# A change to a kernel

A Trainium2 kernel in raw Bass. Each change is traced through the code before it is run; then its result is given, and at the end why.

## The inputs

From the reference program:

~~~python
kernel_name = 'mk_metaformer_d1_conv_nchw512_r4_1ee51f'
~~~

The reference program's inputs, by name, type and shape:

~~~text
x: float32 [16, 128, 16, 16]
L0_conv_w_pw1: float32 [256, 128]
L0_conv_w_pw2: float32 [128, 256]
L0_conv_star_scale: float32 [1]
L0_conv_star_bias: float32 [1]
L0_conv_rw_fc1_w: float32 [64, 128, 1, 1]
L0_conv_rw_fc1_b: float32 [64]
L0_conv_rw_conv_w: float32 [64, 64, 1, 1]
L0_conv_rw_conv_b: float32 [64]
L0_conv_rw_fc2_w: float32 [1024, 64, 1, 1]
L0_conv_rw_fc2_b: float32 [1024]
L0_conv_sp_fc1_w: float32 [64, 128, 3, 3]
L0_conv_sp_fc1_b: float32 [64]
L0_conv_sp_fc2_w: float32 [1024, 64, 3, 3]
L0_conv_sp_fc2_b: float32 [1024]
L0_conv_complex_weights: float32 [16, 9, 4, 2]
L0_conv_spatial_weights: float32 [16, 16, 4]
L0_ffn_gate_w: float32 [8, 128]
L0_ffn_w1: float32 [8, 384, 128]
L0_ffn_w3: float32 [8, 384, 128]
L0_ffn_w2: float32 [8, 128, 384]
~~~

## The kernel

This version passes the check below. Parts that the changes do not touch are left out, as marked.

~~~python
from contextlib import ExitStack
import numpy as np
import concourse.bass as bass
from concourse import mybir
ALU = mybir.AluOpType
ACT = mybir.ActivationFunctionType
AX = mybir.AxisListType
F32 = mybir.dt.float32
F32R = mybir.dt.float32r
I32 = mybir.dt.int32
U32 = mybir.dt.uint32
F16 = mybir.dt.float16
ds = bass.ds
P = 128
DIM = 128
MED = 2 * DIM
NF = 4
SIZE = 16
FS = SIZE // 2 + 1
PIX = SIZE * SIZE
BATCH = 16
PAIRS = BATCH // 2
HALF = 64
TAPS = 9
PAD = SIZE + 2
NTOK = BATCH * PIX
TILES = NTOK // P
E = 8
HID = 384
HC = HID // P
SLOT_TILES = 2 * TILES + E
BUFS = 8
AHEAD = 5
X_CHUNKS = (0, 4, 12, 20, TILES)
GROUPS = 4
GCOLS = 2 * TILES // GROUPS
LN_C_EPS = 1e-6
LN_T_EPS = 1e-5
def fourier_tables():
# ... lines 40 to 44 left out
    def at(ky, kx):
        return (ky % SIZE) * FS + kx
    for par in range(2):
# ... lines 48 to 52 left out
        for n, (ky, kx) in enumerate(full):
# ... lines 54 to 59 left out
            if kx in (0, 8):
                terms = [(at(ky, kx), 0.5, 0.5), (at(-ky, kx), 0.5, -0.5)]
            else:
                terms = [(at(ky, kx), 1.0, 1.0)]
            for b, cr, ci in terms:
# ... lines 65 to 68 left out
        for n, (ky, kx) in enumerate(real):
            row = (len(full) + n) if n < 2 else (64 + len(full) + n - 2)
            cs = np.cos((2 * np.pi / SIZE) * (ky * h + kx * w)).ravel()
            forward[par, :, row] = cs
            inverse[par, row] = cs / PIX
            sel[0, 0, at(ky, kx), par, row] = 1.0
    inverse = np.concatenate([inverse, inverse * np.array([1.0, -1.0])[:, None, None]], axis=2)
    sel = sel.transpose(2, 0, 1, 3, 4).reshape(SIZE * FS, 2, 4, P)
    return (forward.transpose(1, 0, 2).astype(np.float32), inverse.transpose(1, 0, 2).astype(np.float32),
            np.ascontiguousarray(sel.astype(np.float32)))
def wait_done(eng, sem, count):
    if isinstance(count, int) and count <= 0:
        return
    eng.wait_ge(sem, count)
def wait_apart(eng, sem, count):
    if not isinstance(count, int):
        count = eng.to_reg(count)
        eng.wait_ge(sem, 1)
    wait_done(eng, sem, count)
def pair_loop(eng, step):
    step(0, 0)
    step(1, 1)
    with eng.Fori(1, PAIRS // 2 - 1) as n:
        for u in range(2):
            step(n * 2 + u, u)
    step(PAIRS - 2, 0)
    step(PAIRS - 1, 1)
def filter_loop(eng, step):
    for i in range(3):
        step(i, i % 2)
    with eng.Fori(1, PAIRS // 2 - 1) as n:
        for k in range(2):
            step(n * 2 + 1 + k, 1 - k)
    step(PAIRS - 1, 1)
def tile_loop(eng, step):
    for b in range(BUFS):
        step(b, b)
    with eng.Fori(1, SLOT_TILES // BUFS - 1) as n:
        for b in range(BUFS):
            step(n * BUFS + b, b)
    for b in range(BUFS):
        step(SLOT_TILES - BUFS + b, b)
def first(i):
    return isinstance(i, int) and i == 0
def last(i, n):
    return isinstance(i, int) and i == n - 1
def deferred(i):
    return isinstance(i, int) and i >= PAIRS - 2
def flat(ap):
    return ap.rearrange("p a n -> p (a n)")
def metaformer(nc, io):
    with ExitStack() as ctx:
        def sb(name, shape, dt=F32):
            return ctx.enter_context(nc.sbuf_tensor(name, shape, dt))
        tn_dram = nc.dram_tensor("tn_dram", (NTOK, DIM), F32).ap()
        y_dram = nc.dram_tensor("y_dram", (2 * NTOK + SLOT_TILES * P, DIM), F32).ap()
# ... lines 125 to 148 left out
        T = sb("T", [P, TILES, DIM])
        mix = sb("mix", [P, 2, TILES])
        idx_gather = sb("idx_gather", [P, SLOT_TILES], U32)
        idx_scatter = sb("idx_scatter", [P, SLOT_TILES], U32)
        tile_experts = sb("tile_experts", [1, SLOT_TILES // BUFS], I32)
        logits = sb("logits", [P, TILES, E])
        st6 = sb("st6", [P, 2, 4, 6])
# ... lines 156 to 164 left out
        rows = sb("rows", [P, 3, PAIRS, SIZE])
        tap_sum = sb("tap_sum", [P, 3, 3, PAIRS])
        tap_k = sb("tap_k", [P, 5, P])
        rw_k = sb("rw_k", [P, P])
        lg = sb("lg", [P, 2, NF, 2, BATCH])
        lmax = sb("lmax", [P, 2, 32])
        lsum = sb("lsum", [P, 2, 32])
        r_hl = sb("r_hl", [P, 2, 2, P], F32R)
        RS = sb("RS", [P, 2, 2, PAIRS, P], F32R)
        q_i32 = sb("q_i32", [P, 2 * TILES], I32)
        q_i32b = sb("q_i32b", [P, 2 * TILES], I32)
        q_e32 = sb("q_e32", [P, E], I32)
        spec = sb("spec", [P, 2, PAIRS, 512])
        shared = sb("shared", [P, 7680])
        rw2 = sb("rw2", [P, NF * MED])
        idx_g = [sb(f"idx_g{u}", [P, 4], U32) for u in range(2)]
        idx_s = [sb(f"idx_s{u}", [P, 4], U32) for u in range(2)]
        with nc.sbuf_tensor("star", [P, 2, PAIRS, 512], F32) as star, nc.sbuf_tensor("buf", [P, 8, 512], F32) as buf:
            pass
        w_lo = sb("w_lo", [P, 8192], F32R)
        w3_hi = sb("w3_hi", [P, E * HID], F32R)
        xgt_hl = sb("xgt_hl", [P, 2, 2, P], F32R)
        relu_x, sq_x = buf[:, 0:2, :], buf[:, 2:4, :]
        fold = [[buf[:, 4 + 2 * u + e, :] for e in range(2)] for u in range(2)]
        vt_c = [[buf[:, 2 * u + m, :] for m in range(2)] for u in range(2)]
        tnt = [buf[:, 4, :], buf[:, 5, :]]
        sp2 = shared[:, 0:5 * NF * MED].rearrange("p (t n) -> p t n", t=5)
        sel, sel_b = spec[:, 0, PAIRS - 2:PAIRS, :], spec[0:SIZE * FS - P, 1, PAIRS - 2:PAIRS, :]
        def area(tensor, first_col):
            at = [first_col]
            def take(n):
                a = tensor[:, at[0]:at[0] + n]
                at[0] += n
                assert at[0] <= tensor.shape[1]
                return a
            return take
# ... lines 201 to 231 left out
        ff = area(shared[:, :], 0)
        xg, yo = ([ff(P) for _ in range(BUFS)] for _ in range(2))
        xgt = [[xgt_hl[:, u, h] for h in range(2)] for u in range(2)]
        silu, hid, hidt = ([ff(HID), ff(HID)] for _ in range(3))
        w1_hl = (RS[:].rearrange("p c g b m -> p (c g b m)")[:, 0:E * HID], w_lo[:, 0:E * HID])
        w3_hl = (w3_hi[:, :], w_lo[:, E * HID:2 * E * HID])
        cc = area(star_area, 0)
        ya, yb = ([cc(512) for _ in range(4)] for _ in range(2))
        bank = [ctx.enter_context(nc.psum_tensor(f"bank{n}", [P, 512], F32)) for n in range(8)]
        ps_tr, ps_r, ps_pw, ps_x, ps_conv = bank[0], bank[1], bank[2:4], bank[4:6], bank[6:8]
        ps_w, ps_v, ps_y = bank[0:3], (bank[3:5], bank[5:7]), bank[7]
        ps_tot, ps_rank, ps_idx = bank[0], bank[1], bank[2]
        p_x, p_y, p_h1, p_h3, p_ht = bank[0], bank[1], bank[2:4], bank[4:6], bank[6:8]
        S = {n: ctx.enter_context(nc.semaphore(n)) for n in (
            "ident_in consts_in tab_in x_in0 x_in1 x_in2 x_in3 route_in w1_in w3_in w2_in w_hi w_lo pad_zero coef_zero mhalf_set coef_ps "
            "coef_hi coef_lo coef_in a_stats a_aggr a_eps a_rstd a_norm a_tr a_xc a_xp a_pw a_conv a_rw1 a_relu_s "
            "a_relu_r a_rw2 a_rsum a_rows a_relu a_sq a_star a_fold a_dft a_spec r_cols r_full r_taps r_mm "
            "r_log r_max r_sub r_exp r_sum r_rec r_norm r_tr r_hi r_lo r_rows b_w b_sw b_p b_cross b_u b_y "
            "b_vt b_vts b_w2 b_t b_stats b_aggr b_eps b_rstd b_norm b_tn0 b_tn1 b_tr b_tnt "
            "b_gate b_logit q_iota q_tri q_dve q_ready q_exp_done q_count q_ranks q_oh_tile q_oh_ready q_oh_used q_idx_done "
            "q_tables g_idx s_idx f_tr f_xh f_xt f_h f_silu f_act f_ht f_hts f_y f_ys "
            "c_in0 c_in1 c_in2 c_in3 rs_zero k_zero w_zero r_cat c_sum c_done out_sent").split()}
        S.update({f"{n}{b}": ctx.enter_context(nc.semaphore(f"{n}{b}")) for n in ("g_x", "y_out") for b in range(BUFS)})
        def star_at(j, i):
            return flat(star[:, j, ds(i, 1), :])
        def spec_at(lo, hi, e, i):
            return flat(spec[lo:hi, e, ds(i, 1), :])
        def tokens(i):
            return T[:, ds(i * 4, 4), :]
        def routing_rows(eng, kind):
            eng.wait_ge(S["r_hi"], 1)
            eng.wait_ge(S["r_lo"], 1)
            eng.wait_ge(S["rs_zero"], 1)
            for r in range(4):
                row = 16 * (1 - kind) + 4 * r
                eng.dma_start(RS[row:row + 4].rearrange("f c g b m -> f (c g b) m").bitcast(F32),
                              r_hl[:, r % 2, kind, :].bitcast(F32)).then_inc(S["r_rows"], 16)
        CONSTS = 16 * 14
        block = ctx.enter_context(nc.Block())
        @block.sync
        def _(sp):
            x_tiles = io["x"].rearrange("(t p) c -> p t c", p=P)
            consts = ((), ((wp1, "wp1"), (sp1, "sp1")), ((fwd, "fwd"),), ())
            for c in range(4):
                for dst, name in consts[c]:
                    sp.dma_start(dst[:], io[name]).then_inc(S["consts_in"], 16)
                t = X_CHUNKS[c]
                sp.dma_start(T[:, t:X_CHUNKS[c + 1], :], x_tiles[:, t:X_CHUNKS[c + 1], :]).then_inc(S[f"x_in{c}"], 16)
            for dst, name in ((inv, "inv"), (wp2, "wp2"), (route_b, "route_b"),
                              (sw_rows, "sw_rows"), (cw_a, "cw_a"), (cw_b, "cw_b")):
                sp.dma_start(dst[:], io[name]).then_inc(S["tab_in"], 16)
            sp.wait_ge(S["w_zero"], 3)
            sp.dma_start(gate[:, 0:E], io["gate"]).then_inc(S["tab_in"], 16)
            sp.dma_start(sel, io["sel_a"]).then_inc(S["tab_in"], 16)
            sp.dma_start(sel_b, io["sel_b"]).then_inc(S["tab_in"], 16)
            sp.dma_start(sp2[0:HALF, 0:5], io["sp2_even"]).then_inc(S["route_in"], 16)
            sp.dma_start(sp2[HALF:P, 0:4], io["sp2_odd"]).then_inc(S["route_in"], 16)
            for g in range(2):
                sp.dma_start(rw2[HALF * g:HALF * g + HALF], io["rw2"]).then_inc(S["route_in"], 16)
            sp.wait_ge(S["coef_zero"], 1)
            sp.wait_ge(S["coef_hi"], 2)
            sp.wait_ge(S["coef_lo"], 2)
            for r in range(4):
                sp.dma_start(coef[4 * r:4 * r + 4, 0:4, :].bitcast(F32), coef_hl[:, r // 2, 0:4 * P].rearrange(
                    "f (c k) -> f c k", c=4).bitcast(F32)).then_inc(S["coef_in"], 16)
                sp.dma_start(coef[16 + 4 * r:20 + 4 * r, 4:6, :].bitcast(F32), coef_hl[:, r // 2, 4 * P:4 * P + PIX].rearrange(
                    "f (c k) -> f c k", c=2).bitcast(F32)).then_inc(S["coef_in"], 16)
            routing_rows(sp, 0)
            def store_tn(i, u):
                sp.wait_ge(S["b_norm"], i + 1)
                sp.dma_start(tn_dram[ds(i * (4 * P), 4 * P), :].rearrange("(q p) d -> p q d", p=P),
                             xn[:, u, :, :]).then_inc(S[f"b_tn{u}"], 16)
            pair_loop(sp, store_tn)
            sp.wait_ge(S["b_u"], 2 * PAIRS)
            sp.dma_start(w1s, io["w1"]).then_inc(S["w1_in"], 16)
            sp.dma_start(w3s, io["w3"]).then_inc(S["w3_in"], 16)
            sp.wait_ge(S["b_cross"], 2 * PAIRS)
            sp.dma_start(w2s, io["w2"]).then_inc(S["w2_in"], 16)
            for b in range(BUFS):
                sp.wait_ge(S[f"y_out{b}"], 16 * (SLOT_TILES // BUFS))
            y_tok = y_dram[0:2 * NTOK, :].rearrange("(k t p) d -> k p t d", k=2, p=P)
            for i in range(PAIRS):
                u = i % 4
                wait_done(sp, S["c_done"], i - 3)
                sp.dma_start(ya[u].rearrange("p (t d) -> p t d", t=4), y_tok[0, :, 4 * i:4 * i + 4, :])\
                    .then_inc(S[f"c_in{u}"], 16)
                sp.dma_start(yb[u].rearrange("p (t d) -> p t d", t=4), y_tok[1, :, 4 * i:4 * i + 4, :])\
                    .then_inc(S[f"c_in{u}"], 16)
        @block.gpsimd
        def _(pool):
# ... lines 322 to 330 left out
            pool.affine_select(out=tri[:, :], in_=tri[:, :], compare_op=ALU.is_gt, fill=0.0, base=0,
                               pattern=[[1, P]], channel_multiplier=-1).then_inc(S["q_tri"], 1)
            pool.memset(RS[:].rearrange("p c g b m -> p (c g b m)").bitcast(F32), 0.0).then_inc(S["rs_zero"], 1)
            pool.memset(tap_k[:].rearrange("p t b -> p (t b)"), 0.0).then_inc(S["k_zero"], 1)
            pool.memset(rw_k[:, :], 0.0).then_inc(S["k_zero"], 1)
            pool.wait_ge(S["mhalf_set"], 1)
            def inv_std(aggr, added, done, eps, i, u):
                wait_apart(pool, S[aggr], i + 1)
                pool.tensor_scalar(var_eps[:, u, :], mv[:, u, :, 1], eps, None, ALU.add).then_inc(S[added], 1)
                wait_apart(pool, S[added], i + 1)
                pool.tensor_tensor(rstd[:, u, :], var_eps[:, u, :], mhalf[:, :], ALU.pow).then_inc(S[done], 1)
            def border(i, u):
                wait_apart(pool, S["a_xc"], i + 1)
                wait_done(pool, S["a_conv"], i - 1)
                pool.tensor_copy(xp[:, u, :, 1:SIZE + 1, 1:SIZE + 1],
                                 xc[:, u, :].rearrange("p (g a b) -> p g a b", g=2, a=SIZE)).then_inc(S["a_xp"], 1)
            def fold_rows(i, u):
                pool.wait_ge(S["a_star"], i * 2 + 2)
                wait_done(pool, S["a_dft"], i * 2 - 2)
                pool.tensor_tensor(fold[u][0], star_at(0, i), star_at(1, i), ALU.add).then_inc(S["a_fold"], 1)
                pool.tensor_tensor(fold[u][1], star_at(0, i), star_at(1, i), ALU.subtract)\
                    .then_inc(S["a_fold"], 1)
            def phase_a(i, u):
                if not last(i, PAIRS):
                    inv_std("a_aggr", "a_eps", "a_rstd", LN_C_EPS, i + 1, 1 - u)
                if not deferred(i):
                    fold_rows(i, u)
                if not last(i, PAIRS):
                    border(i + 1, 1 - u)
            inv_std("a_aggr", "a_eps", "a_rstd", LN_C_EPS, 0, 0)
            pool.wait_ge(S["pad_zero"], 1)
            border(0, 0)
            pair_loop(pool, phase_a)
            fold_rows(PAIRS - 2, 0)
            fold_rows(PAIRS - 1, 1)
            pool.wait_ge(S["a_conv"], PAIRS)
            pool.wait_ge(S["r_taps"], 2)
            for ap, pat, base, cm in (
                    (q_rev.rearrange("p (t e) -> p t e", e=E), [[0, TILES], [-1, E]], E, 0),
                    (id_row, [[P, GCOLS]], 1, 1),
                    (slot_row, [[1, P], [0, GCOLS]], 0, 0),
                    (tile_row, [[1, SLOT_TILES], [0, GCOLS]], 0, 0),
                    (q_offset.rearrange("p (g j) -> p g j", g=GROUPS), [[GCOLS * P, GROUPS], [0, SLOT_TILES]], 0, 0),
                    (q_trash, [[P, SLOT_TILES]], 2 * NTOK + 1, 1),
                    (q_jtok.rearrange("p (e j) -> p e j", e=E), [[0, E], [P, SLOT_TILES]], 0, 0)):
                pool.iota(ap, pat, base=base, channel_multiplier=cm,
                          allow_small_or_imprecise_dtypes=True).then_inc(S["q_iota"], 1)
            pool.memset(q_one, 1.0).then_inc(S["q_iota"], 1)
            for b in range(BUFS):
                pool.memset(q_power[:, b::BUFS], float(E ** b)).then_inc(S["q_iota"], 1)
            def spatial(i, u):
                for j in range(2):
                    pool.wait_ge(S["b_sw"], i * 2 + j + 1)
                    wait_done(pool, S["b_vt"], i * 2 - 2)
                    pool.tensor_tensor(u_c[u][j], star_at(j, i), sw_c[j], ALU.mult).then_inc(S["b_u"], 1)
            def spectral(i, u):
                for e in range(2):
                    pool.wait_ge(S["b_cross"], i * 2 + e + 1)
                    wait_done(pool, S["b_vt"], i * 2 - 2)
                    pool.tensor_tensor(y_c[u][e], prod[e], cross[e], ALU.add).then_inc(S["b_y"], 1)
            def phase_b(i, u):
                if not last(i, PAIRS):
                    spatial(i + 1, 1 - u)
                if not first(i):
                    inv_std("b_aggr", "b_eps", "b_rstd", LN_T_EPS, i - 1, 1 - u)
                if not last(i, PAIRS):
                    spectral(i + 1, 1 - u)
            spatial(0, 0)
            spectral(0, 0)
            filter_loop(pool, phase_b)
            inv_std("b_aggr", "b_eps", "b_rstd", LN_T_EPS, PAIRS - 1, 1)
            for n, (w, hl) in enumerate(((w1s, w1_hl), (w3s, w3_hl))):
                pool.wait_ge(S["w_hi"], n + 1)
                pool.tensor_tensor(hl[1], w, hl[0].bitcast(F32), ALU.subtract).then_inc(S["w_lo"], 1)
            pool.wait_ge(S["q_tables"], 1)
            for u in range(2):
                pool.wait_ge(S[f"b_tn{u}"], 16 * (PAIRS // 2))
            def gather(j, b):
                quad, col = b // 4, b % 4
                wait_apart(pool, S["f_tr"], j - BUFS + 1 if col else j - 4)
                if col == 0:
                    pool.tensor_copy(idx_g[quad][:, :], idx_gather[:, ds(j, 4)]).then_inc(S["g_idx"], 4)
                    wait_apart(pool, S["g_idx"], j + 4)
                pool.indirect_dma_start(xg[b], None, tn_dram, bass.IndirectOffsetOnAxis(
                    ap=idx_g[quad][:, col:col + 1], axis=0)).then_inc(S[f"g_x{b}"], 16)
            def scatter(j, b):
                wait_apart(pool, S["f_ys"], j + 1)
                quad, col = b // 4, b % 4
                if col == 0:
                    pool.tensor_copy(idx_s[quad][:, :], idx_scatter[:, ds(j, 4)]).then_inc(S["s_idx"], 4)
                    wait_apart(pool, S["s_idx"], j + 4)
                pool.indirect_dma_start(y_dram, bass.IndirectOffsetOnAxis(ap=idx_s[quad][:, col:col + 1], axis=0),
                                        yo[b], None).then_inc(S[f"y_out{b}"], 16)
            for b in range(AHEAD):
                gather(b, b)
            def step(j, b):
                if not isinstance(j, int) or j + AHEAD < SLOT_TILES:
                    gather(j + AHEAD, (b + AHEAD) % BUFS)
                if not isinstance(j, int) or j >= 2:
                    scatter(j - 2, (b - 2) % BUFS)
            tile_loop(pool, step)
            scatter(SLOT_TILES - 2, BUFS - 2)
            scatter(SLOT_TILES - 1, BUFS - 1)
        @block.scalar
        def _(act):
            act.dma_start(ident[:, :], io["ident"]).then_inc(S["ident_in"], 16)
            act.dma_start(rw1[:, :], io["rw1"]).then_inc(S["consts_in"], 16)
# ... lines 438 to 446 left out
            def image(i, u):
                act.wait_ge(S["a_tr"], i + 1)
                wait_done(act, S["a_rw1"], i - 1)
                wait_done(act, S["a_xp"], i - 1)
                act.activation(xc[:, u, :], ps_tr[:, :], ACT.Copy).then_inc(S["a_xc"], 1)
            def star_relu(i):
                for j in range(2):
                    act.wait_ge(S["a_pw"], i * 2 + j + 1)
                    wait_done(act, S["a_sq"], i * 2 + j - 1)
                    act.activation(relu_x[:, j, :], ps_pw[j][:, :], ACT.Relu).then_inc(S["a_relu"], 1)
            def star_square(i):
                for j in range(2):
                    act.wait_ge(S["a_relu"], i * 2 + j + 1)
                    wait_done(act, S["a_star"], i * 2 + j - 1)
                    act.activation(sq_x[:, j, :], relu_x[:, j, :], ACT.Square).then_inc(S["a_sq"], 1)
            def phase_a(i, u):
# ... lines 463 to 465 left out
                act.wait_ge(S["a_conv"], i + 1)
                act.activation(s_all[:, ds(i, 1), :, :].rearrange("p o a b -> p (o a b)"), ps_conv[u][:, 0:PIX],
                               ACT.Relu, bias=sp1_b[:, 0:1]).then_inc(S["a_relu_s"], 1)
                act.wait_ge(S["a_rw1"], i + 1)
# ... lines 470 to 473 left out
                act.activation(r2[:, :], ps_r[:, 0:PIX], ACT.Relu, bias=rwc_b[:, 0:1],
                               accum_out=rsum[:, ds(i, 1)]).then_inc(S["a_rsum"], 1)
            image(0, 0)
            act.wait_ge(S["consts_in"], CONSTS)
            pair_loop(act, phase_a)
            star_relu(PAIRS - 2)
            star_square(PAIRS - 2)
            act.wait_ge(S["coef_ps"], 1)
            act.activation(coef_hl[:, 0, 0:4 * P], ps_x[0][0:NF, :], ACT.Copy).then_inc(S["coef_hi"], 1)
            act.activation(coef_hl[:, 0, 4 * P:4 * P + PIX], sw_rows[:, :], ACT.Copy).then_inc(S["coef_hi"], 1)
            act.wait_ge(S["r_sub"], 1)
            lg_flat = lg[:].rearrange("p s f c b -> p (s f c b)")
            act.activation(lg_flat, lg_flat, ACT.Exp).then_inc(S["r_exp"], 1)
            star_relu(PAIRS - 1)
            act.wait_ge(S["r_tr"], 1)
            act.activation(r_hl[:, 0, :, :].rearrange("p s m -> p (s m)"), ps_tr[:, 0:2 * P], ACT.Copy)\
                .then_inc(S["r_hi"], 1)
            routing_rows(act, 1)
            star_square(PAIRS - 1)
            def spatial(i):
                for j in range(2):
                    act.wait_ge(S["b_w"], i * 6 + j + 1)
                    wait_done(act, S["b_u"], i * 2 + j - 1)
                    act.activation(sw_c[j], ps_w[j][:, :], ACT.Copy).then_inc(S["b_sw"], 1)
            def branch_copy(i, u, m):
                act.wait_ge(S["b_vt"], i * 2 + m + 1)
                wait_done(act, S["b_w2"], i - 1)
                act.activation(vt_c[u][m], ps_v[u][m][:, :], ACT.Copy).then_inc(S["b_vts"], 1)
            def gate_copy(i, u):
                act.wait_ge(S["b_tr"], i + 1)
                wait_done(act, S["b_gate"], i - 1)
                act.activation(tnt[u], ps_v[1 - u][0][:, :], ACT.Copy).then_inc(S["b_tnt"], 1)
            def phase_b(i, u):
                if not last(i, PAIRS):
                    spatial(i + 1)
                branch_copy(i, u, 0)
                if not isinstance(i, int) or i >= 2:
                    gate_copy(i - 2, u)
                branch_copy(i, u, 1)
# ... lines 513 to 518 left out
            for n, (w_in, w, hl) in enumerate((("w1_in", w1s, w1_hl), ("w3_in", w3s, w3_hl))):
                act.wait_ge(S[w_in], 16)
                if n == 0:
                    act.wait_ge(S["b_w"], 6 * PAIRS)
                else:
                    act.wait_ge(S["b_gate"], PAIRS)
                act.activation(hl[0], w, ACT.Copy).then_inc(S["w_hi"], 1)
            def x_high(j, u):
                act.wait_ge(S["f_tr"], j + 1)
                wait_done(act, S["f_h"], j - 1)
                act.activation(xgt[u][0], p_x[:, 0:P], ACT.Copy).then_inc(S["f_xh"], 1)
            def hidden_copy(j, u):
                act.wait_ge(S["f_ht"], j + 1)
                wait_done(act, S["f_y"], j - 1)
                act.activation(hidt[u], p_ht[u][:, 0:HID], ACT.Copy).then_inc(S["f_hts"], 1)
            def step(j, u):
                if not last(j, SLOT_TILES):
                    x_high(j + 1, 1 - u)
                act.wait_ge(S["f_h"], j + 1)
                wait_done(act, S["f_act"], j - 1)
                act.activation(silu[u], p_h1[u][:, 0:HID], ACT.Silu).then_inc(S["f_silu"], 1)
                if not first(j):
                    hidden_copy(j - 1, 1 - u)
# ... lines 542 to 550 left out
        def _(pe):
            pe.wait_ge(S["ident_in"], 16)
            def transposes(i, u):
                pe.wait_ge(S["a_norm"], i + 1)
                wait_done(pe, S["a_xc"], i)
                for t in range(4):
                    mm = pe.transpose(ps_tr[:, t * P:(t + 1) * P], xn[:, u, t, :], ident[:, :])
                mm.then_inc(S["a_tr"], 1)
            def star_matmul(i, u):
                pe.wait_ge(S["a_xc"], i + 1)
                for j in range(2):
                    wait_done(pe, S["a_relu"], i * 2 + j - 1)
                    for g in range(2):
                        mm = pe.matmul(ps_pw[j][:, g * MED:(g + 1) * MED],
                                       xc[:, u, (2 * g + j) * P:(2 * g + j + 1) * P], wp1[:, :], start=True, stop=True)
                    mm.then_inc(S["a_pw"], 1)
            def forward(i, u):
                for e in range(2):
                    pe.wait_ge(S["a_fold"], i * 2 + e + 1)
                    wait_done(pe, S["a_spec"], i * 2 + e - 1)
                    pe.matmul(ps_x[e][:, :], fwd[:, e, :], fold[u][e], start=True, stop=True).then_inc(S["a_dft"], 1)
# ... lines 572 to 612 left out
                block_k = slice(k % 4 * P, (k % 4 + 1) * P)
                for t in range(5):
                    pe.matmul(ps_conv[k // 4][:, block_k], sp2[:, t, k * P:(k + 1) * P], tap_k[:, t, :],
                              start=(t == 0), stop=(t == 4))
                mm = pe.matmul(bank[k // 4][:, block_k], rw2[:, k * P:(k + 1) * P], rw_k[:, :], start=True, stop=True)
            mm.then_inc(S["r_mm"], 1)
            star_matmul(PAIRS - 1, 1)
            pe.wait_ge(S["coef_lo"], 2)
            forward(PAIRS - 2, 0)
            pe.wait_ge(S["r_norm"], 1)
            for s in range(2):
                mm = pe.transpose(ps_tr[:, s * P:(s + 1) * P], lg[:, s].rearrange("p f c b -> p (f c b)"),
                                  ident[:, :])
            mm.then_inc(S["r_tr"], 1)
            pe.wait_ge(S["coef_in"], 16 * 8)
            pe.wait_ge(S["r_rows"], 16 * 8)
            pe.wait_ge(S["a_relu"], 2 * PAIRS)
            ring = (4, 5, 0, 2, 1, 3)
            def filters(i, order):
                free = ((("b_cross", i * 2 - 1),), (("b_p", i * 2),), (("b_cross", i * 2),),
                        (("b_sw", i * 2 + 1),), (("b_sw", i * 2 + 2),), (("b_p", i * 2 + 1),))
                for n in order:
                    for name, count in free[n]:
                        wait_done(pe, S[name], count)
                    pe.matmul(ps_w[n % 3][:, :], coef[:, ring[n], :],
                              RS[:, :, :, ds(i, 1), :].rearrange("r c g b m -> r g c (b m)"), start=True, stop=True)\
                        .then_inc(S["b_w"], 1)
            def branch(i, u, m):
                pe.wait_ge(S["b_u"], i * 2 + 2)
                if not isinstance(i, int) or i >= 3:
                    if m == 0:
                        pe.wait_ge(S["b_tnt"], i - 2)
                    else:
                        pe.wait_ge(S["b_logit"], i - 2)
                wait_done(pe, S["b_vts"], i * 2 - 3 + m)
                for g in range(2):
                    for j in range(2):
                        pe.matmul(ps_v[u][m][:, (2 * g + j) * P:(2 * g + j + 1) * P],
                                  u_c[u][j][:, g * MED + m * P:g * MED + (m + 1) * P], ident[:, :],
                                  start=(g == 0 and j == 0), stop=False, is_transpose=True)
                pe.wait_ge(S["b_y"], i * 2 + 2)
                for e in range(2):
                    for g in range(2):
                        mm = pe.matmul(ps_v[u][m][:, g * PIX:(g + 1) * PIX],
                                       y_c[u][e][:, g * MED + m * P:g * MED + (m + 1) * P], inv[:, e, :],
                                       start=False, stop=(e == 1 and g == 1))
                mm.then_inc(S["b_vt"], 1)
            def project(i, u):
                pe.wait_ge(S["b_vts"], i * 2 + 2)
                wait_done(pe, S["b_t"], i)
                for t in range(4):
                    for m in range(2):
                        mm = pe.matmul(ps_y[:, t * P:(t + 1) * P], vt_c[u][m][:, t * P:(t + 1) * P], wp2[:, m, :],
                                       start=(m == 0), stop=(m == 1))
                mm.then_inc(S["b_w2"], 1)
            def turn_tokens(i, u):
                pe.wait_ge(S["b_norm"], i + 1)
                wait_done(pe, S["b_vts"], min(2 * PAIRS, i * 2 + 4) if isinstance(i, int) else i * 2 + 4)
                for t in range(4):
                    mm = pe.transpose(ps_v[1 - u][0][:, t * P:(t + 1) * P], xn[:, u, t, :], ident[:, :])
                mm.then_inc(S["b_tr"], 1)
            def gating(i, u):
                pe.wait_ge(S["b_tnt"], i + 1)
                for t in range(4):
                    mm = pe.matmul(ps_v[1 - u][1][:, t * P:(t + 1) * P], tnt[u][:, t * P:(t + 1) * P], gate[:, :],
                                   start=True, stop=True)
                mm.then_inc(S["b_gate"], 1)
            def phase_b(i, u):
                lagging = not isinstance(i, int) or i >= 2
                if not last(i, PAIRS):
                    filters(i + 1, (0, 1, 2))
# ... lines 684 to 717 left out
            pe.wait_ge(S["w2_in"], 16)
            pe.wait_ge(S["q_tables"], 1)
            def transpose_x(j, b):
                pe.wait_ge(S[f"g_x{b}"], (j - b) * (16 // BUFS) + 16)
                wait_done(pe, S["f_xt"], j)
                pe.transpose(p_x[:, 0:P], xg[b], ident[:, :]).then_inc(S["f_tr"], 1)
            def turn(j, u):
                pe.wait_ge(S["f_act"], j + 1)
                wait_done(pe, S["f_hts"], j - 1)
                for c in range(HC):
                    mm = pe.transpose(p_ht[u][:, c * P:(c + 1) * P], hid[u][:, c * P:(c + 1) * P], ident[:, :])
                mm.then_inc(S["f_ht"], 1)
            def experts_of(n):
                word = pe.value_load(tile_experts[0:1, ds(n, 1)], min_val=0, max_val=E ** BUFS - 1)
                return [(word // E ** k) % E for k in range(BUFS)]
            def down(j, u, e):
                pe.wait_ge(S["f_hts"], j + 1)
                wait_done(pe, S["f_ys"], j)
                for c in range(HC):
                    mm = pe.matmul(p_y[:, 0:DIM], hidt[u][:, c * P:(c + 1) * P], w2s[:, c, ds(e * DIM, DIM)],
                                   start=(c == 0), stop=(c == HC - 1))
                mm.then_inc(S["f_y"], 1)
            def step(j, b):
                u = b % 2
                if not last(j, SLOT_TILES):
                    transpose_x(j + 1, (b + 1) % BUFS)
                if b == 0:
                    n = j // BUFS
                    before[:] = experts_of(n - 1)[-2:] if not first(j) else []
                    held[:] = experts_of(n)
                cols = ds(held[b] * HID, HID)
                pe.wait_ge(S["f_xt"], j + 1)
                wait_done(pe, S["f_act"], j - 1)
# ... lines 751 to 754 left out
                if not first(j):
                    turn(j - 1, 1 - u)
                if not isinstance(j, int) or j >= 2:
                    down(j - 2, u, held[b - 2] if b >= 2 else before[b])
            held, before = [], []
            transpose_x(0, 0)
# ... lines 761 to 765 left out
        def _(dve):
            def stats(ph, i, u):
                for t in range(4):
                    op = dve.bn_stats(st6[:, u, t, :], flat(T[:, ds(i * 4 + t, 1), :]))
                op.then_inc(S[ph + "_stats"], 1)
                wait_apart(dve, S[ph + "_stats"], i + 1)
                for t in range(4):
                    op = dve.bn_aggr(mv[:, u, t, :], st6[:, u, t, :])
                op.then_inc(S[ph + "_aggr"], 1)
            def normalise(ph, i, u):
                dve.wait_ge(S[ph + "_rstd"], i + 1)
                for t in range(4):
                    op = dve.tensor_scalar(xn[:, u, t, :], flat(T[:, ds(i * 4 + t, 1), :]), mv[:, u, t, 0:1],
                                           rstd[:, u, t:t + 1], ALU.subtract, ALU.mult)
                op.then_inc(S[ph + "_norm"], 1)
            def star_scale(i):
                for j in range(2):
                    dve.wait_ge(S["a_sq"], i * 2 + j + 1)
                    dve.tensor_scalar(star_at(j, i), sq_x[:, j, :], star_s[:, 0:1], star_b[:, 0:1], ALU.mult, ALU.add)\
                        .then_inc(S["a_star"], 1)
            def spectrum_copy(i):
                for e in range(2):
                    dve.wait_ge(S["a_dft"], i * 2 + e + 1)
                    dve.tensor_copy(spec_at(0, P, e, i), ps_x[e][:, :]).then_inc(S["a_spec"], 1)
            def phase_a(i, u):
                if isinstance(i, int) and i < 2:
                    for c in ((1,), (2, 3))[i]:
                        dve.wait_ge(S[f"x_in{c}"], 16)
# ... lines 794 to 837 left out
            for s, banks in ((0, ps_conv), (1, bank[0:2])):
                for h in range(2):
                    dve.scalar_tensor_tensor(
                        out=lg[:, s].rearrange("p f c b -> p (f c) b")[:, 4 * h:4 * h + 4],
                        in0=banks[h][:, :].rearrange("p (k n) -> p k n", k=4)[:, :, 0:BATCH], scalar=1.0 / PIX,
                        in1=route_b[:, 8 * s + 4 * h:8 * s + 4 * h + 4].unsqueeze(2).to_broadcast([P, 4, BATCH]),
                        op0=ALU.mult, op1=ALU.add).then_inc(S["r_log"], 1)
            lg_f = lg[:].rearrange("p s f c b -> p s f (c b)")
            dve.wait_ge(S["r_log"], 4)
            dve.tensor_reduce(lmax[:, :, :], lg_f.rearrange("p s f r -> p s r f"), AX.X, ALU.max)\
                .then_inc(S["r_max"], 1)
            dve.wait_ge(S["r_max"], 1)
            dve.tensor_tensor(lg_f, lg_f, lmax[:, :, :].unsqueeze(2).to_broadcast([P, 2, NF, 32]), ALU.subtract)\
                .then_inc(S["r_sub"], 1)
            dve.wait_ge(S["r_exp"], 1)
            dve.tensor_reduce(lsum[:, :, :], lg_f.rearrange("p s f r -> p s r f"), AX.X, ALU.add)\
                .then_inc(S["r_sum"], 1)
            dve.wait_ge(S["r_sum"], 1)
            dve.reciprocal(lmax[:, :, :], lsum[:, :, :]).then_inc(S["r_rec"], 1)
            dve.wait_ge(S["r_rec"], 1)
            dve.tensor_tensor(lg_f, lg_f, lmax[:, :, :].unsqueeze(2).to_broadcast([P, 2, NF, 32]), ALU.mult)\
                .then_inc(S["r_norm"], 1)
            spectrum_copy(PAIRS - 2)
            dve.wait_ge(S["r_hi"], 1)
            dve.tensor_tensor(r_hl[:, 1, :, :].rearrange("p s m -> p (s m)"), ps_tr[:, 0:2 * P],
                              r_hl[:, 0, :, :].rearrange("p s m -> p (s m)").bitcast(F32), ALU.subtract)\
                .then_inc(S["r_lo"], 1)
            star_scale(PAIRS - 1)
            spectrum_copy(PAIRS - 1)
            def filter_products(i, e):
                n_p, n_s = (2, 3) if e == 0 else (4, 5)
                dve.wait_ge(S["b_w"], i * 6 + n_p + 1)
                wait_done(dve, S["b_y"], i * 2 + e - 1)
                dve.tensor_tensor(prod[e], spec_at(0, P, e, i), ps_w[n_p % 3][:, :], ALU.mult)\
                    .then_inc(S["b_p"], 1)
                dve.wait_ge(S["b_w"], i * 6 + n_s + 1)
                dve.tensor_tensor(cross[e][0:64], spec_at(64, P, e, i), ps_w[n_s % 3][0:64, :], ALU.mult)
                dve.tensor_tensor(cross[e][64:P], spec_at(0, 64, e, i), ps_w[n_s % 3][64:P, :], ALU.mult)\
                    .then_inc(S["b_cross"], 1)
            def residual(i, u):
                dve.wait_ge(S["b_w2"], i + 1)
                dve.tensor_tensor(tokens(i), tokens(i), ps_y[:, :].rearrange("p (t d) -> p t d", t=4), ALU.add)\
                    .then_inc(S["b_t"], 1)
                wait_apart(dve, S["b_t"], i + 1)
                stats("b", i, u)
            def normalise_tokens(i, u):
                wait_done(dve, S[f"b_tn{u}"], i * 8 - 8 * u)
                wait_done(dve, S["b_tr"], i - 1)
                normalise("b", i, u)
            def logit_copy(i, u):
                dve.wait_ge(S["b_gate"], i + 1)
                dve.tensor_copy(logits[:, ds(i * 4, 4), :],
                                ps_v[1 - u][1][:, :].rearrange("p (t e) -> p t e", t=4)[:, :, 0:E])\
                    .then_inc(S["b_logit"], 1)
            def phase_b(i, u):
                if not last(i, PAIRS):
                    filter_products(i + 1, 0)
                if not first(i):
                    residual(i - 1, 1 - u)
                if not last(i, PAIRS):
                    filter_products(i + 1, 1)
                if not first(i):
                    normalise_tokens(i - 1, 1 - u)
                if not isinstance(i, int) or i >= 2:
                    logit_copy(i - 2, u)
            filter_products(0, 0)
# ... lines 904 to 907 left out
            for i in range(PAIRS - 2, PAIRS):
                logit_copy(i, i % 2)
            done = [0]
            def then(op):
                done[0] += 1
                op.then_inc(S["q_dve"], 1)
                dve.wait_ge(S["q_dve"], done[0])
            def by_tile(a):
                return a.rearrange("p (t e) -> p t e", e=E)
            def over_experts(a):
                return a.unsqueeze(2).to_broadcast([P, TILES, E])
            dve.wait_ge(S["b_logit"], PAIRS)
            dve.wait_ge(S["q_iota"], 8 + BUFS)
            source = logits[:, :, :]
            for k in range(2):
# ... lines 923 to 977 left out
            then(dve.scalar_tensor_tensor(out=q_digit[0:1, :], in0=q_inv[0:1, :], scalar=float(E - 1),
                                          in1=q_power[0:1, :], op0=ALU.min, op1=ALU.mult))
            then(dve.tensor_reduce(q_v[0:1, 0:SLOT_TILES // BUFS], q_digit[0:1, :].rearrange("p (n b) -> p n b", b=BUFS),
                                   AX.X, ALU.add))
            then(dve.tensor_copy(tile_experts[0:1, :], q_v[0:1, 0:SLOT_TILES // BUFS]))
            dve.wait_ge(S["q_oh_used"], GROUPS)
            by_group = ps_idx[:, 0:GROUPS * SLOT_TILES]
            then(dve.scalar_tensor_tensor(out=q_ids, in0=by_group, scalar=0.0, in1=q_offset, op0=ALU.is_gt, op1=ALU.mult))
            then(dve.tensor_tensor(q_ids, q_ids, by_group, ALU.add))
            then(dve.tensor_reduce(q_v, q_ids.rearrange("p (g j) -> p j g", g=GROUPS), AX.X, ALU.add))
            then(dve.tensor_scalar(q_inv, q_v, 0.0, None, ALU.is_equal))
            then(dve.tensor_tensor(q_inv, q_inv, q_trash, ALU.mult))
            then(dve.tensor_tensor(q_v, q_v, q_inv, ALU.add))
            then(dve.tensor_scalar(idx_scatter[:, :], q_v, -1.0, None, ALU.add))
            dve.tensor_scalar(idx_gather[:, :], idx_scatter[:, :], NTOK - 1, None, ALU.bitwise_and)\
                .then_inc(S["q_tables"], 1)
            def x_low(j, u):
                dve.wait_ge(S["f_xh"], j + 1)
                wait_done(dve, S["f_h"], j - 1)
                dve.tensor_tensor(xgt[u][1], p_x[:, 0:P], xgt[u][0].bitcast(F32), ALU.subtract).then_inc(S["f_xt"], 1)
            def y_copy(j, b):
                dve.wait_ge(S["f_y"], j + 1)
                wait_done(dve, S[f"y_out{b}"], (j - b) * (16 // BUFS))
                dve.tensor_copy(yo[b], p_y[:, 0:DIM]).then_inc(S["f_ys"], 1)
            def step(j, b):
                u = b % 2
                if not last(j, SLOT_TILES):
                    x_low(j + 1, 1 - u)
                if not isinstance(j, int) or j >= 3:
                    y_copy(j - 3, (b - 3) % BUFS)
                dve.wait_ge(S["f_silu"], j + 1)
                wait_done(dve, S["f_ht"], j - 1)
                dve.tensor_tensor(hid[u], silu[u], p_h3[u][:, 0:HID], ALU.mult).then_inc(S["f_act"], 1)
            x_low(0, 0)
            tile_loop(dve, step)
            for j in range(SLOT_TILES - 3, SLOT_TILES):
                y_copy(j, j % BUFS)
            for i in range(PAIRS):
                u = i % 4
                dve.wait_ge(S[f"c_in{u}"], 32 * (i // 4 + 1))
                for k, y in enumerate((ya[u], yb[u])):
                    for t in range(4):
                        tile = T[:, 4 * i + t, :]
                        op = dve.scalar_tensor_tensor(out=tile, in0=y[:, t * DIM:(t + 1) * DIM],
                                                      scalar=mix[:, k, 4 * i + t:4 * i + t + 1], in1=tile,
                                                      op0=ALU.mult, op1=ALU.add)
                    if k == 0:
                        op.then_inc(S["c_sum"], 1)
                        dve.wait_ge(S["c_sum"], i + 1)
# ... lines 1027 to 1059 left out
def kernel(**inputs):
    import concourse.bacc as bacc
    from concourse.bass_utils import run_bass_kernel_spmd
    arrays = layouts(**{k: np.asarray(a) for k, a in inputs.items()})
    nc = bacc.Bacc("TRN2", target_bir_lowering=False, num_devices=1)
    io = {k: nc.dram_tensor(f"in_{k}", a.shape, mybir.dt.from_np(a.dtype), kind="ExternalInput").ap()
          for k, a in arrays.items()}
    io["out"] = nc.dram_tensor("out", (NTOK, DIM), F32, kind="ExternalOutput").ap()
    metaformer(nc, io)
    r = run_bass_kernel_spmd(nc, [{f"in_{k}": a for k, a in arrays.items()}], core_ids=[0])
    out = r.results[0]["out"]
    return np.ascontiguousarray(out.reshape(BATCH, SIZE, SIZE, DIM).transpose(0, 3, 1, 2))
~~~

## The check

Each version is built for the chip and then run in the instruction-level simulator with its race detector on. The run must end, and the outputs must be finite and agree with the reference within bounds. A version can fail by a data race, a semaphore race, a deadlock, NaN or inf, wrong values, a read of memory that it has not written, or a refusal by the build. The simulator fills memory that was never written with NaN and refuses most reads of bytes that still belong to an earlier tile. The race detector takes semaphore waits and drains, with what follows from them, as order. Queue order serves between TensorE's matmuls and transposes, except in the row-tile case below; on another engine it does not order a compute instruction's write after an earlier compute instruction's read, whatever the distance. It also counts as data races, when nothing orders them, two engines on one PSUM bank and 32-partition quadrant, reads included; two matmuls from different row tiles of one tiling mode into one bank and quadrant; and two Pool instructions in which different Q7 cores both read or both write the same 16 partitions, the cores being counted from each operand's start partition. A wait on an engine's compute instruction covers its earlier compute instructions. Most reads of SBUF or PSUM bytes last written under another tensor's name are refused, padding included.

## Change 1, to the kernel above

~~~diff
--- before.py
+++ after.py
@@ -246,7 +246,7 @@
             "ident_in consts_in tab_in x_in0 x_in1 x_in2 x_in3 route_in w1_in w3_in w2_in w_hi w_lo pad_zero coef_zero mhalf_set coef_ps "
             "coef_hi coef_lo coef_in a_stats a_aggr a_eps a_rstd a_norm a_tr a_xc a_xp a_pw a_conv a_rw1 a_relu_s "
             "a_relu_r a_rw2 a_rsum a_rows a_relu a_sq a_star a_fold a_dft a_spec r_cols r_full r_taps r_mm "
-            "r_log r_max r_sub r_exp r_sum r_rec r_norm r_tr r_hi r_lo r_rows b_w b_sw b_p b_cross b_u b_y "
+            "r_log r_max r_sub r_exp r_sum r_rec r_norm r_tr r_hi r_lo r_rows r_rows_pool b_w b_sw b_p b_cross b_u b_y "
             "b_vt b_vts b_w2 b_t b_stats b_aggr b_eps b_rstd b_norm b_tn0 b_tn1 b_tr b_tnt "
             "b_gate b_logit q_iota q_tri q_dve q_ready q_exp_done q_count q_ranks q_oh_tile q_oh_ready q_oh_used q_idx_done "
             "q_tables g_idx s_idx f_tr f_xh f_xt f_h f_silu f_act f_ht f_hts f_y f_ys "
@@ -258,14 +258,13 @@
             return flat(spec[lo:hi, e, ds(i, 1), :])
         def tokens(i):
             return T[:, ds(i * 4, 4), :]
-        def routing_rows(eng, kind):
+        def routing_rows(eng, blocks, done):
             eng.wait_ge(S["r_hi"], 1)
             eng.wait_ge(S["r_lo"], 1)
             eng.wait_ge(S["rs_zero"], 1)
-            for r in range(4):
-                row = 16 * (1 - kind) + 4 * r
-                eng.dma_start(RS[row:row + 4].rearrange("f c g b m -> f (c g b) m").bitcast(F32),
-                              r_hl[:, r % 2, kind, :].bitcast(F32)).then_inc(S["r_rows"], 16)
+            for r in blocks:
+                eng.dma_start(RS[4 * r:4 * r + 4].rearrange("f c g b m -> f (c g b) m").bitcast(F32),
+                              r_hl[:, r % 2, 1 - r // 4, :].bitcast(F32)).then_inc(S[done], 16)
         CONSTS = 16 * 14
         block = ctx.enter_context(nc.Block())
         @block.sync
@@ -296,7 +295,7 @@
                     "f (c k) -> f c k", c=4).bitcast(F32)).then_inc(S["coef_in"], 16)
                 sp.dma_start(coef[16 + 4 * r:20 + 4 * r, 4:6, :].bitcast(F32), coef_hl[:, r // 2, 4 * P:4 * P + PIX].rearrange(
                     "f (c k) -> f c k", c=2).bitcast(F32)).then_inc(S["coef_in"], 16)
-            routing_rows(sp, 0)
+            routing_rows(sp, range(5), "r_rows")
             def store_tn(i, u):
                 sp.wait_ge(S["b_norm"], i + 1)
                 sp.dma_start(tn_dram[ds(i * (4 * P), 4 * P), :].rearrange("(q p) d -> p q d", p=P),
@@ -362,7 +361,6 @@
             border(0, 0)
             pair_loop(pool, phase_a)
             fold_rows(PAIRS - 2, 0)
-            fold_rows(PAIRS - 1, 1)
             pool.wait_ge(S["a_conv"], PAIRS)
             pool.wait_ge(S["r_taps"], 2)
             for ap, pat, base, cm in (
@@ -378,6 +376,8 @@
             pool.memset(q_one, 1.0).then_inc(S["q_iota"], 1)
             for b in range(BUFS):
                 pool.memset(q_power[:, b::BUFS], float(E ** b)).then_inc(S["q_iota"], 1)
+            routing_rows(pool, range(5, 8), "r_rows_pool")
+            fold_rows(PAIRS - 1, 1)
             def spatial(i, u):
                 for j in range(2):
                     pool.wait_ge(S["b_sw"], i * 2 + j + 1)
@@ -406,10 +406,9 @@
             for u in range(2):
                 pool.wait_ge(S[f"b_tn{u}"], 16 * (PAIRS // 2))
             def gather(j, b):
+                wait_apart(pool, S["f_tr"], j - BUFS + 1)
                 quad, col = b // 4, b % 4
-                wait_apart(pool, S["f_tr"], j - BUFS + 1 if col else j - 4)
                 if col == 0:
-                    pool.tensor_copy(idx_g[quad][:, :], idx_gather[:, ds(j, 4)]).then_inc(S["g_idx"], 4)
                     wait_apart(pool, S["g_idx"], j + 4)
                 pool.indirect_dma_start(xg[b], None, tn_dram, bass.IndirectOffsetOnAxis(
                     ap=idx_g[quad][:, col:col + 1], axis=0)).then_inc(S[f"g_x{b}"], 16)
@@ -417,7 +416,6 @@
                 wait_apart(pool, S["f_ys"], j + 1)
                 quad, col = b // 4, b % 4
                 if col == 0:
-                    pool.tensor_copy(idx_s[quad][:, :], idx_scatter[:, ds(j, 4)]).then_inc(S["s_idx"], 4)
                     wait_apart(pool, S["s_idx"], j + 4)
                 pool.indirect_dma_start(y_dram, bass.IndirectOffsetOnAxis(ap=idx_s[quad][:, col:col + 1], axis=0),
                                         yo[b], None).then_inc(S[f"y_out{b}"], 16)
@@ -488,7 +486,6 @@
             act.wait_ge(S["r_tr"], 1)
             act.activation(r_hl[:, 0, :, :].rearrange("p s m -> p (s m)"), ps_tr[:, 0:2 * P], ACT.Copy)\
                 .then_inc(S["r_hi"], 1)
-            routing_rows(act, 1)
             star_square(PAIRS - 1)
             def spatial(i):
                 for j in range(2):
@@ -625,7 +622,8 @@
                                   ident[:, :])
             mm.then_inc(S["r_tr"], 1)
             pe.wait_ge(S["coef_in"], 16 * 8)
-            pe.wait_ge(S["r_rows"], 16 * 8)
+            pe.wait_ge(S["r_rows"], 16 * 5)
+            pe.wait_ge(S["r_rows_pool"], 16 * 3)
             pe.wait_ge(S["a_relu"], 2 * PAIRS)
             ring = (4, 5, 0, 2, 1, 3)
             def filters(i, order):
@@ -991,6 +989,12 @@
             then(dve.tensor_scalar(idx_scatter[:, :], q_v, -1.0, None, ALU.add))
             dve.tensor_scalar(idx_gather[:, :], idx_scatter[:, :], NTOK - 1, None, ALU.bitwise_and)\
                 .then_inc(S["q_tables"], 1)
+            def gather_rows(j, b):
+                dve.tensor_copy(idx_g[b // 4][:, :], idx_gather[:, ds(j, 4)]).then_inc(S["g_idx"], 4)
+            def scatter_rows(j, b):
+                for k in range(4):
+                    wait_done(dve, S[f"y_out{(b + k) % BUFS}"], (j - b) * (16 // BUFS) + (0 if (b + k) < BUFS else 16))
+                dve.tensor_copy(idx_s[b // 4][:, :], idx_scatter[:, ds(j, 4)]).then_inc(S["s_idx"], 4)
             def x_low(j, u):
                 dve.wait_ge(S["f_xh"], j + 1)
                 wait_done(dve, S["f_h"], j - 1)
@@ -1005,9 +1009,16 @@
                     x_low(j + 1, 1 - u)
                 if not isinstance(j, int) or j >= 3:
                     y_copy(j - 3, (b - 3) % BUFS)
+                if b % 4 == 2 and (not isinstance(j, int) or j + 6 < SLOT_TILES):
+                    gather_rows(j + 6, (b + 6) % BUFS)
+                if b % 4 == 0:
+                    scatter_rows(j, b)
                 dve.wait_ge(S["f_silu"], j + 1)
                 wait_done(dve, S["f_ht"], j - 1)
                 dve.tensor_tensor(hid[u], silu[u], p_h3[u][:, 0:HID], ALU.mult).then_inc(S["f_act"], 1)
+            dve.wait_ge(S["q_tables"], 1)
+            gather_rows(0, 0)
+            gather_rows(4, 4)
             x_low(0, 0)
             tile_loop(dve, step)
             for j in range(SLOT_TILES - 3, SLOT_TILES):
~~~

### Trace

1. The diff, hunk by hunk.
- A semaphore `r_rows_pool` is added.
- `routing_rows` takes a block list and a semaphore. It touches `RS` rows `4r..4r+3` and `r_hl`.
- SP issues blocks 0 to 4 on `r_rows`.
- Pool: `fold_rows(PAIRS - 1, 1)` moves below the iotas and memsets, and blocks 5 to 7 on `r_rows_pool` go before it.
- `gather` waits `f_tr >= j - 7` for every column. Its copy into `idx_g` is gone.
- `scatter` loses its copy into `idx_s`.
- ACT loses `routing_rows(act, 1)`.
- PE waits `r_rows >= 80` and `r_rows_pool >= 48`.
- DVE gains `gather_rows` and `scatter_rows`, called from `step`, with a prologue for tiles 0 and 4.

2. Semaphore budget. The name list holds roughly 115 names and the per-buffer ones add 16, so one more stays far below the 256 the Trainium skill's overview gives.

3. Do the blocks still carry the same rows? Formerly kind 1 filled rows 0 to 15 and kind 0 filled rows 16 to 31, with half `r % 2`. Now r=0..3 gives rows 0, 4, 8, 12 with kind `1 - 0 = 1`. r=4..7 gives rows 16, 20, 24, 28 with kind 0, and `r % 2` equals `(r-4) % 2`. Each moves 4·32·128 = 16384 elements from 128·128. SP adds 5·16 = 80 and Pool 3·16 = 48, matching both waits.

4. Is the DMA legal from Pool? The Trainium skill's DMA page says a cast needs SWDGE and that a float32r destination always casts. Both sides are bitcast to F32, so this is a plain copy, which Pool may issue. `RS` was zeroed under `rs_zero`, and that wait is in the helper. `r_hl` has both halves once `r_hi` and `r_lo` are met. PE reads `RS` in `filters` only after both full counts.

5. Does ACT lose an order it needed? The removed call waited on `r_hi`, `r_lo` and `rs_zero`. Next on ACT is `star_square(7)`, which reads `relu_x` after `a_relu` 15 and 16 and rewrites `sq_x` after `a_star` 13 and 14. It has its own waits. `spatial` reads bank 0 after `b_w`. The PE write to bank 0 must follow the DVE read of `ps_tr` in the `r_lo` instruction: PE waits `r_rows`, SP issued those after `r_lo`, so that order survives.

6. Can Pool now deadlock at `r_lo` before folding pair 7? `r_lo` needs `spectrum_copy(6)`, hence `a_dft` 14, hence `forward(6)`, hence `a_fold` 14, given by `fold_rows(PAIRS - 2, 0)`, still ahead on Pool. `r_hi` needs `r_tr`, which PE issues after `forward(6)` and `r_norm`. None needs `a_fold` 15. `fold_rows(7)` waits `a_star >= 16`, and `star_scale(7)` comes after `r_lo` on DVE anyway. Pool does not wait for its own three DMAs, so PE gets `r_rows_pool` whichever side of it the unprinted `forward(7)` stands. No cycle.

7. Do the iotas and memsets lose protection? They used to come after the wait `a_star >= 16`. Now only `a_conv >= 8`, `r_taps >= 2` and earlier Pool waits precede them. Their targets are carved in lines 201 to 231, left out. The two explicit waits stand directly before them, and both would be largely implied by the `a_star` wait if that were the guard relied on. An alias with something still read later, such as `sp2`, cannot be shown from printed lines; this remains a residual risk.

8. `gather_rows` counts. SLOT_TILES = 72. The prologue gives `g_idx` 4 and 8. DVE step 2 writes tiles 8..11 (12), step 6 writes 12..15 (16). In the loop n=1..7; at j=62 tiles 68..71 bring it to 72, and the slice 68..71 ends inside the 72 columns. At j=66, 72 < 72 is false. `gather(68)` waits for 72, met. Quads: j=2 gives b 0 and quad 0; j=6 gives b 4 and quad 1; both match.

9. Can DVE overwrite `idx_g` while a gather reads it? At j=2, `idx_g[0]` held tiles 0..3. Before the copy, `x_low(3)` waits `f_xh >= 4`, ACT's `x_high(3)` waited `f_tr >= 4`, and PE's `transpose_x(3)` waited `g_x3 >= 16`, with the waits for 0..2 earlier. At j=6, `x_low(7)` covers tiles 4..7. At j=62, `x_low(63)` covers 60..63, the contents of quad 1. Each gather has landed, so the old `j - 4` wait has no work left.

10. `xg[b]` reuse with the weaker wait: `gather(8)` writes `xg[0]`, whose last reader is transpose 0, and waits `f_tr >= 1`. A dynamic tile 13 waits for 6, which covers tile 5.

11. `scatter_rows` waits. b is 0 or 4, so `b + k` never reaches 8 and the addend is 0. j=0 and j=4 wait for nothing, being first uses. j=8 waits `y_out0..3 >= 16`, the scatters of 0..3 that read `idx_s[0]`. j=12 waits `y_out4..7 >= 16`. j=64 waits for 128, the eighth scatter of each buffer, tiles 56..59. `s_idx` reaches 4 at j=0 and 72 at j=68, as `scatter(68)` requires.

12. Can these waits hang? DVE at step 8 needs scatter 3, issued in Pool step 5 after `f_ys >= 4`, which `y_copy(3)` gives in DVE step 6. Pool's way there passes `gather(8)` (rows from DVE step 2, `f_tr >= 1`) and `gather(10)` (`f_tr >= 3`). At step 12, scatter 7 in Pool step 9 needs `y_copy(7)` of DVE step 10, and `gather(12)` needs rows from DVE step 6. Every supply is earlier. For j=64, scatter 59 needs DVE step 62.

13. Could a wait be met by a different increment? The next increment of `y_out0` after 16 comes from scatter 8, which needs `y_copy(8)` in DVE step 11, later than the wait at step 8. `g_idx` and `s_idx` are now raised by DVE alone, in order, and Pool waits on exact totals.

14. Who writes the sources? `idx_scatter` is finished under `then`; `idx_gather` is covered by the added `q_tables` wait on DVE itself, needed since the skill warns that a same-engine read-after-write is unsafe. The indices stay below 17408, under 2^24, so they would be exact even through fp32. Both operands are SBUF.

15. Weighing. The riskiest printed access is the DVE rewrite of `idx_g[quad]` under possible outstanding gathers; `dve.wait_ge(S["f_xh"], j + 1)` in `x_low(j + 1)` closes it. The `idx_s` rewrite is closed by its four `y_out` waits. The unresolved item is the placement of the iota targets. The forecast is a pass.

Verdict before the run: it passes the check (chance of passing: 80 in 100).

### Result

The version passed the check.

## Why change 1 passed

A near version failed with a data race:

~~~text
RaceCondition: Single-core race (core 0)
WRITE(idx_g) without proper synchronization with prior op READ(idx_g) that updates g_x5 to 16, but this WRITE only waited on g_x5 >= 0.
Prior Instruction I-495 :  PL DMACopy out=[dt.float32@shared_set+640:[[7680, 128], [1, 128]]] in=[dt.float32@tn_dram_set:[[128, 4096], [1, 128]], dt.uint32@idx_g_set+5:[[8, 128], [1, 1]], R[Pool_last_index_493]] queue=qPoolDynamic mode=Copy oob_is_err=True cce_op=AluOpType.bypass single_packet=False ant_dge_precooked=False  update:S[g_x5]+=16
Current Instruction I-509 :  PL TensorCopy out=[dt.uint32@idx_g_set:[[8, 128], [1, 8]]] in=[dt.uint32@idx_gather_set+8:[[72, 128], [1, 8]]]  update:S[g_idx]+=8
~~~

From that version to this one:

~~~diff
--- before.py
+++ after.py
@@ -178,6 +178,6 @@
         shared = sb("shared", [P, 7680])
         rw2 = sb("rw2", [P, NF * MED])
-        idx_g = sb("idx_g", [P, BUFS], U32)
-        idx_s = sb("idx_s", [P, BUFS], U32)
+        idx_g = [sb(f"idx_g{u}", [P, 4], U32) for u in range(2)]
+        idx_s = [sb(f"idx_s{u}", [P, 4], U32) for u in range(2)]
         with nc.sbuf_tensor("star", [P, 2, PAIRS, 512], F32) as star, nc.sbuf_tensor("buf", [P, 8, 512], F32) as buf:
             pass
@@ -408,15 +408,15 @@
             def gather(j, b):
                 wait_apart(pool, S["f_tr"], j - BUFS + 1)
-                if b == 0:
-                    pool.tensor_copy(idx_g[:, :], idx_gather[:, ds(j, BUFS)]).then_inc(S["g_idx"], BUFS)
-                    wait_apart(pool, S["g_idx"], j + BUFS)
+                quad, col = b // 4, b % 4
+                if col == 0:
+                    wait_apart(pool, S["g_idx"], j + 4)
                 pool.indirect_dma_start(xg[b], None, tn_dram, bass.IndirectOffsetOnAxis(
-                    ap=idx_g[:, b:b + 1], axis=0)).then_inc(S[f"g_x{b}"], 16)
+                    ap=idx_g[quad][:, col:col + 1], axis=0)).then_inc(S[f"g_x{b}"], 16)
             def scatter(j, b):
                 wait_apart(pool, S["f_ys"], j + 1)
-                if b == 0:
-                    pool.tensor_copy(idx_s[:, :], idx_scatter[:, ds(j, BUFS)]).then_inc(S["s_idx"], BUFS)
-                    wait_apart(pool, S["s_idx"], j + BUFS)
-                pool.indirect_dma_start(y_dram, bass.IndirectOffsetOnAxis(ap=idx_s[:, b:b + 1], axis=0),
+                quad, col = b // 4, b % 4
+                if col == 0:
+                    wait_apart(pool, S["s_idx"], j + 4)
+                pool.indirect_dma_start(y_dram, bass.IndirectOffsetOnAxis(ap=idx_s[quad][:, col:col + 1], axis=0),
                                         yo[b], None).then_inc(S[f"y_out{b}"], 16)
             for b in range(AHEAD):
@@ -990,4 +990,10 @@
             dve.tensor_scalar(idx_gather[:, :], idx_scatter[:, :], NTOK - 1, None, ALU.bitwise_and)\
                 .then_inc(S["q_tables"], 1)
+            def gather_rows(j, b):
+                dve.tensor_copy(idx_g[b // 4][:, :], idx_gather[:, ds(j, 4)]).then_inc(S["g_idx"], 4)
+            def scatter_rows(j, b):
+                for k in range(4):
+                    wait_done(dve, S[f"y_out{(b + k) % BUFS}"], (j - b) * (16 // BUFS) + (0 if (b + k) < BUFS else 16))
+                dve.tensor_copy(idx_s[b // 4][:, :], idx_scatter[:, ds(j, 4)]).then_inc(S["s_idx"], 4)
             def x_low(j, u):
                 dve.wait_ge(S["f_xh"], j + 1)
@@ -1004,7 +1010,14 @@
                 if not isinstance(j, int) or j >= 3:
                     y_copy(j - 3, (b - 3) % BUFS)
+                if b % 4 == 2 and (not isinstance(j, int) or j + 6 < SLOT_TILES):
+                    gather_rows(j + 6, (b + 6) % BUFS)
+                if b % 4 == 0:
+                    scatter_rows(j, b)
                 dve.wait_ge(S["f_silu"], j + 1)
                 wait_done(dve, S["f_ht"], j - 1)
                 dve.tensor_tensor(hid[u], silu[u], p_h3[u][:, 0:HID], ALU.mult).then_inc(S["f_act"], 1)
+            dve.wait_ge(S["q_tables"], 1)
+            gather_rows(0, 0)
+            gather_rows(4, 4)
             x_low(0, 0)
             tile_loop(dve, step)
~~~

The easiest place to break is the rewrite of `idx_g[quad]` while a gather still reads its offsets.

In the near version one Pool copy refilled all eight columns at `b == 0`, behind `wait_apart(pool, S["f_tr"], j - BUFS + 1)`. For tile 8 that is `f_tr >= 1`. The earlier `scatter(0)` wait on `f_ys` also carries `x_low(4)`, so gathers 0 to 4 are covered and gather 5 is the first open one. The message names exactly that: I-495 reads `idx_g_set+5` and updates `g_x5`, while I-509 overwrites all eight columns with `g_x5 >= 0`.

In the passing version DVE calls `gather_rows(j + 6, (b + 6) % BUFS)` after `x_low(j + 1, 1 - u)`. At j = 2 its `dve.wait_ge(S["f_xh"], j + 1)` is `f_xh >= 4`. ACT reached that through `f_tr >= 4`, and PE through `g_x0` to `g_x3`, the only readers of quad 0. Tiles 4 to 7, still in flight, read the other tensor.

`scatter_rows` waits on its four `y_out` semaphores directly.

The deciding rule, that a compute write over bytes an earlier DMA reads must follow that DMA's completion, here known through its completion semaphore, is shown by the message. The Trainium skill's DMA page likewise makes that semaphore the author's ordering.

On a chip. No chip run of this version is shown, and a pass in the simulator leaves that open.

The trace in hindsight. The forecast was right. Step 9 decided it, with 11 for `idx_s` and 12 for the absence of a cycle. Recounted: `g_idx` is 8 + 16·4 = 72, `s_idx` is 18·4 = 72, the `y_out` wait at j = 64 is 128, and the largest scatter index is 17407. Step 7 rested on left-out lines, the areas of the iota targets; the pass settles that doubt for the checker only. Step 6 left the place of `forward(7)` open and argued correctly that either side works. The trace did not say that whole-width tensors refilled behind the same `f_tr` wait would race.

To carry over. When a refill of DMA offset columns moves to another engine or its wait is loosened, list every indirect DMA still able to read the overwritten columns and trace a wait back to each one's own completion semaphore.
